# A change to a kernel

A Trainium2 kernel in raw Bass. Each change is traced through the code before it is run; then its result is given, and at the end why.

## The inputs

The reference program's inputs, by name, type and shape:

~~~text
x: float32 [16, 256, 320]
ctx_2048: float32 [16, 256, 512]
fside_S_0: float32 [256]
L0_xattn_Wq: float32 [320, 320]
L0_xattn_Wk: float32 [512, 320]
L0_xattn_Wv: float32 [512, 320]
L0_xattn_Wk_ip: float32 [512, 320]
L0_xattn_Wv_ip: float32 [512, 320]
L0_xattn_Wout: float32 [320, 320]
L0_xattn_bout: float32 [320]
L1_xattn_W_q: float32 [320, 320]
L1_xattn_W_k: float32 [512, 320]
L1_xattn_W_v: float32 [512, 320]
L1_xattn_W_k_ip: float32 [512, 320]
L1_xattn_W_v_ip: float32 [512, 320]
L1_xattn_W_out: float32 [320, 320]
L1_xattn_b_out: float32 [320]
~~~

## The kernel

This version passes the check below. Parts that the changes do not touch are left out, as marked.

~~~python
from contextlib import ExitStack
import concourse.bass as bass
from concourse import mybir
F32 = mybir.dt.float32
F32R = mybir.dt.float32r
I32 = mybir.dt.int32
ALU = mybir.AluOpType
ACT = mybir.ActivationFunctionType
AX = mybir.AxisListType
B, S, C, CD, H, D = 16, 256, 320, 512, 20, 16
T = 256
HG = 4
NGRP = H // HG
SLOT = 32
CK, CC = 112, (0, 112, 208)
TWICE = 3 * CK - C
CO, TWICE_O = (0, 112, 209), 3 * CK - C - 1
MT = [(0, 112), (112, 112), (224, 96)]
OF_GROUP = ((0,), (0, 1), (1,), (1, 2), (2,))
KC = CD // 128
Q_PARTS = (0, 1, 0)
K_PARTS = (0, 0, 1)
KQ, KM = 65, 65
STACKS = 2 * len(Q_PARTS)
LEAD, ROWS = 11, 2
SCALE = float(D) ** -0.5
EPS = 1e-12
ROOT_STEPS, ROOT_SEED = 12, float(0x5f3759df)
NP = 8
S1, G1 = B * H, B * NGRP
# ... lines 31 to 33 left out
N2 = NT - 128
NIP = B * NI
NS, NZ = 4, 6
# ... lines 37 to 49 left out
NORM, ONCE = -9, -6
ROOTS = tuple(range(2 * H, 2 * H + 32, 4))
FILL0, WV0, WO0 = 4 - H, (-7 - H, -3 - H), -8
WQ_IN, WQ_HI, WQ_LO = S1 - 39, S1 - 35, S1 - 34
WK_IN, WK_HI, WK_LO = S1 - 38, S1 - 33, S1 - 32
WV_IN, WV_HI, WV_LO = S1 - 28, S1 - 24, S1 - 23
WO_IN, WO_HI, WO_LO = S1 + 35, S1 + 41, (S1 + 43, S1 + 46, S1 + 49)
MASKS_IN, SMALL = S1 - 21, S1 - 19
ONES_OF = (S1 - 18, S1 + 2)
def of0(t, off):
    b, r = divmod(t - off, H)
    return b + 1 if r == 0 and 0 <= b + 1 < B else None
def of1(t, off):
    return of0(t - S1, off)
def at0(t, name, *at):
    for b in range(B):
        off = LATE0.get(b, AT0).get(name, AT0[name])
        for n in at:
            off = off[n]
        if t == off + H * (b - 1):
            return b
    return None
def slot1(b, name, *at):
    off = LATE1.get(b, AT1).get(name, AT1[name])
    for n in at:
        off = off[n]
    return off
def at1(t, name, *at):
    for b in range(B):
        if t - S1 == slot1(b, name, *at) + H * (b - 1):
            return b
    return None
def both(t, off0, off1):
    return fore(of0(t, off0), of1(t, off1))
def fore(b0, b1):
    return [b for b in (b0, None if b1 is None else B + b1) if b is not None]
def due_group(t, off, lo=0, hi=2 * G1):
    g, r = divmod(t - off, HG)
    return g if r == 0 and lo <= g < hi else None
def stacked(b):
    return 16 * STACKS * b + (16 if b > B else 0)
def mrows(g):
    return 16 * (g // 2 + 1)
class Ring:
    def __init__(self, banks):
        self.banks, self.freed, self.until, self.bank = banks, [None] * len(banks), [T0] * len(banks), {}
    def take(self, key, freed, until, among):
        n = min(range(among), key=lambda i: self.until[i])
        free, self.freed[n], self.until[n] = self.freed[n], freed, until
        self.bank[key] = self.banks[n]
        return self.bank[key], free
def product(e, out, pairs):
    for n, (lhs, rhs) in enumerate(pairs):
        ins = e.matmul(out, lhs, rhs, start=(n == 0), stop=(n == len(pairs) - 1))
    return ins
def product3(e, out, lhs, rhs, cut_l, cut_r, chunks):
    return product(e, out, [(cut_l(lhs[i], c), cut_r(rhs[j], c)) for c in range(chunks) for i, j in ((0, 0), (1, 0), (0, 1))])
def semaphores(nc, ctx, names):
    return {n: ctx.enter_context(nc.semaphore("s_" + n)) for n in names.split()}
def whole(w_dr):
    return w_dr.rearrange("(k p) n -> p k n", p=128)
def build(nc, ctx, a, parts_h, sel_h, rows_h, vall, x1, x1_t, out):
    def tiles(stack):
        def sb(name, shape, dt=F32):
            return stack.enter_context(nc.sbuf_tensor(name, shape, dt))
        def pair(name, shape):
            return sb(name + "H", shape, F32R), sb(name + "L", shape, F32R)
        return sb, pair
    with ExitStack() as raw:
        sb, _ = tiles(raw)
        WQR, WKR, WVR, WOR = ([sb(f"{n}R{i}", [128, k, C]) for i in range(2)] for n, k in (("WQ", 3), ("WK", KC), ("WV", KC), ("WO", 3)))
    sb, pair = tiles(ctx)
    WQ, WK, WV, WO = pair("WQ", [128, 3, C]), pair("WK", [128, KC, C]), pair("WV", [128, KC, C]), pair("WO", [128, 3, C])
    IDENT, MASK, HALF = sb("IDENT", [128, 128]), sb("MASK", [128, 2]), sb("HALF", [128, NIP])
    XT, XTS = sb("XT", [128, 3, S]), pair("XTS", [128, 3, S])
    CT, CTS = sb("CT", [128, KC, T]), pair("CTS", [128, KC, T])
    QKF, PARTS = sb("QKF", [128, 3, 2 * S]), sb("PARTS", [128, 3, 2, 2 * S], F32R)
    QS, KS = sb("QS", [TRK0, H, S], F32R), sb("KS", [TRK0, H, T], F32R)
    MX, MN, NH = sb("MX", [128, 2, 2, 2 * HG]), sb("MN", [128, 2, 2, 4 * HG], F32R), sb("NH", [128, 2, 8 * HG])
    P, PVS = sb("P", [128, NP, 2 * S]), sb("PVS", [128, 2 * S])
    HS, HT, XB = sb("HS", [128, 2, C + 1]), pair("HT", [128, 3, S]), sb("XB", [128, 2, C])
    VB = sb("VB", [128, 2, 2, H, SLOT])
    KIP, RN = sb("KIP", [128, 3, NIP]), sb("RN", [128, 2, NIP])
    ZS = [sb(f"ZS{k}", [128, S]) for k in range(3)]
    with ExitStack() as first:
        sb, pair = tiles(first)
        with ExitStack() as raw:
            WVIR = [raw.enter_context(nc.sbuf_tensor(f"WVIR{i}", [128, KC, C], F32)) for i in range(2)]
        WVI = pair("WVI", [128, KC, C])
        VA, TA, ST = sb("VA", [NT0, 2, H, SLOT]), sb("TA", [128, 2, 2 * S]), sb("ST", [128, 2, 2 * S])
        SN, TMP = sb("SN", [128, 2, 2, NI0]), sb("TMP", [128, 2, 2, NI0])
        G0, TP, TPT, TPM = sb("G0", [NT0, T]), sb("TP", [128, 2, NT0]), sb("TPT", [NT0, S]), sb("TPM", [128, 4, 2])
        ON0 = sb("ON0", [128, 2, 2, 2, H * NV0])
        R1, IPONE = sb("R1", [128, 2, 2, H]), sb("IPONE", [128, H])
        sb("in_fm", [128, 224])
        YT = sb("YT", [128, 3, S])
    with ExitStack() as second:
        sb, pair = tiles(second)
        PH = sb("PH", [128, NS, 2 * S], F32R)
        sb("in_wvi0", [128, 128])
        VMASK, E21 = sb("VMASK", [80, C]), sb("E21", [128, SLOT])
        sb("in_wvi", [128, 32])
        SC, RZ = sb("SC", [128, 3, 2, 80]), sb("RZ", [128, 2, H])
        sb("in_va", [128, 118])
        VIP = sb("VIP", [80, 2, C + 1])
        PM, ZP = sb("PM", [128, 2, 2 * S]), sb("ZP", [128, 2, 2 * S])
        GH, GL = sb("GH", [128, 2, 3, 128], F32R), sb("GL", [128, 2, 3, 128], F32R)
        ZS += [sb(f"ZS{k}", [128, S]) for k in range(3, 5)]
        sb("in_tp", [128, 58])
        ON1, FU, NRM = sb("ON1", [128, 2, 2, H * NV]), sb("FU", [128, 5, 2, 80]), sb("NRM", [128, 4, 2, H])
        PT, FM = sb("PT", [80, S]), sb("FM", [128, 3, 2, H])
    ZS += [PVS[:, S:2 * S]]
    def bank(name):
        return ctx.enter_context(nc.psum_tensor(name, [128, 512], F32))
    NAT = [bank(f"NAT{k}") for k in range(2)]
    TR = [bank(f"TR{k}") for k in range(2)]
    PV = bank("PV")
    ring = Ring([bank(f"MISC{k}") for k in range(2)] + [bank("GP")])
    GP = ring.banks[2]
    def take(key, freed, t, slots=None):
        return ring.take(key, freed, t + (slots or (1.3 if t < S1 else 0.8)), 3 if t < S1 - 2 else 2)
    flat = P[:, :, :].rearrange("p r n -> p (r n)")
    ki_raw, vi_raw = (flat[:, n:n + KC * C].rearrange("p (k n) -> p k n", n=C) for n in (0, KC * C))
    CIP, SQ = (flat[:, n:n + KC * NIP].rearrange("p (k n) -> p k n", n=NIP) for n in (2 * KC * C, 2 * KC * C + KC * NIP))
    ONES, VALL = flat[:, 3072:3200], flat[0:NIP, 3200:3200 + C]
    q = semaphores(nc, ctx, "w_q w_k w_v w_o w_rest sel x_in c_in xn_in spilled0 spilled1 spilled2 stack0 stack1 stack2 stack3 stack4 "
                   "mrow0 mrow1 mxw0 mxw1 store store_t fill clear clear_q w_hi w_lo xt_hi xt_lo ct_hi ct_lo qk qk_f qk_hi qk_lo "
                   "tl tpm texp tp tpt tpts g0 g0s snm sn stm st vm v nat mx nh nm tr sum exp pv pvs ont on "
                   "rec num hs hst ht_hi ht_lo om y yt yts w_cip w_ip once once_s once_q norm rn vall_out "
                   "sel_h clear1 w1_q w1_k w1_v w1_o w1_m w1_hi w1_lo ready pads vfix gr vc gh gl ctn vip_in vip sc tail ph pm gp zp zs "
                   "cmb xl_in g0z fill0 nrm fu fexp tx ptt pt")
    FILLS = 6
    block = ctx.enter_context(nc.Block())
    XL = XT[:, :, :].rearrange("p c s -> p (c s)")[:, 0:2 * C].rearrange("p (a c) -> p a c", c=C)
    def of_v(b):
        return 3 * min(b, B) + 2 * max(b - B, 0)
    def heads_of(b):
        return ON1[:, b % 2, :, :].rearrange("p a (h s) -> p a h s", s=NV)
    def tr_free(e, s):
        if s >= 2:
            e.wait_ge(q["sum"] if s - 2 < S1 else q["exp"], s - 1)
    def root_step(e, b, n):
        z, y, w = NRM[:, 0, :, :], NRM[:, 1, :, :], NRM[:, 2, :, :]
        if n == 0:
            if b == 0:
                e.wait_ge(q["hs"], B)
                e.wait_ge(q["pv"], G1)
            e.wait_ge(q["on"], G1 + NGRP * (b + 1))
            e.tensor_scalar(z, heads_of(b)[:, :, :, D + 5], 1e-30, None, ALU.max).then_inc(q["nrm"], 1)
            return
        e.wait_ge(q["nrm"], ROOT_STEPS * b + n)
        if n == 1:
            e.tensor_scalar(w.bitcast(I32), z.bitcast(I32), 1, None, ALU.logical_shift_right).then_inc(q["nrm"], 1)
        elif n == 2:
            e.tensor_scalar(y.bitcast(I32), w.bitcast(I32), -1.0, ROOT_SEED, ALU.mult, ALU.add).then_inc(q["nrm"], 1)
        elif n % 3 == 0:
            e.tensor_tensor(w, y, z, ALU.mult).then_inc(q["nrm"], 1)
        elif n % 3 == 1:
            e.scalar_tensor_tensor(w, w, -0.5, y, ALU.mult, ALU.mult).then_inc(q["nrm"], 1)
        else:
            e.scalar_tensor_tensor(y, w, 1.5, y, ALU.add, ALU.mult).then_inc(q["nrm"], 1)
    def parts_low(e, b, m):
        mn = MT[m][1]
        e.tensor_tensor(PARTS[0:mn, m, 1, :], QKF[0:mn, m, :], PARTS[0:mn, m, 0, :].bitcast(F32), ALU.subtract).then_inc(q["qk_lo"], 1)
    @block.tensor
    def _(e):
        for t in range(T0, T1):
# ... lines 217 to 236 left out
            if b is not None:
# ... lines 238 to 248 left out
                ins.then_inc(q["stm"], 1)
            s = t + LEAD
            if 0 <= s < 2 * S1:
                b, h = divmod(s, H)
                if s == 0:
                    e.wait_ge(q["w_rest"], 3 * 16)
                    e.wait_ge(q["clear"], 3)
                    e.wait_ge(q["clear_q"], 1)
                if h % HG == 0:
                    e.wait_ge(q[f"stack{h // HG}"], stacked(b + 1))
                if s >= 2:
                    e.wait_ge(q["mx"], s - 1)
                if s >= S1 + 2:
                    e.wait_ge(q["sc"], s - S1 - 1)
                for i in range(2):
                    ins = e.matmul(NAT[s % 2][:, i * T:(i + 1) * T], QS[0:KQ, h, i * 128:(i + 1) * 128],
                                   KS[0:KQ, h, :], start=True, stop=True)
                ins.then_inc(q["nat"], 1)
            s = t
            if 0 <= s < 2 * S1:
                b, h = divmod(s, H)
                if h % HG == 0:
                    e.wait_ge(q[f"mrow{s // HG % 2}"], mrows(s // HG))
                    if b == 0:
                        e.wait_ge(q["sel"], 16)
                tr_free(e, s)
                w, t1 = (TRK0, T) if b < B else (TRK1, NT)
                for i in range(2):
                    t_i = min((i + 1) * 128, t1)
                    ins = e.matmul(TR[s % 2][0:t_i - i * 128, i * S:(i + 1) * S], KS[0:w, h, i * 128:t_i],
                                   QS[0:w, h, :], start=True, stop=True)
                ins.then_inc(q["tr"], 1)
            s = t - 2 - S1
            if 0 <= s < S1:
                b, h = divmod(s, H)
                p, k = b % 2, s % NS
                if s == 0 and ring.freed[2]:
                    e.wait_ge(*ring.freed[2])
                if h == 0:
                    e.wait_ge(q["gl"], 3 * (b + 1))
                e.wait_ge(q["ph"], s + 1)
                if s:
                    e.wait_ge(q["zp"], s)
                p0, p1 = PH[:, k, 0:S], PH[0:N2, k, S:2 * S]
                product(e, GP[:, 0:S], [(GH[:, p, 0, :], p0), (GL[:, p, 0, :], p0)])
                product(e, GP[:, S:2 * S], [(GH[:, p, 1, :], p0), (GL[:, p, 1, :], p0), (GH[0:N2, p, 2, :], p1),
                                            (GL[0:N2, p, 2, :], p1)]).then_inc(q["gp"], 1)
            g = due_group(t, HG + 1, 0, G1)
            if g is not None:
                b, hg = divmod(g, NGRP)
                heads = [(j, HG * hg + j, (HG * g + j) % NP) for j in range(HG)]
                if hg == 0:
                    e.wait_ge(q["v"], 3 * (b + 1))
                e.wait_ge(q["exp"], HG * g + HG)
                if g:
                    e.wait_ge(q["pvs"], g)
                for j, h, r in heads:
                    e.matmul(PV[SLOT * j:SLOT * (j + 1), 0:S], VA[:, b % 2, h, :], P[0:NT0, r, 0:S], start=True, stop=True)
                for i in range(2):
                    for j, h, r in heads:
                        ins = e.matmul(PV[SLOT * j:SLOT * (j + 1), S:2 * S], VB[:, b % 2, i, h, :], P[:, r, i * S:(i + 1) * S],
                                       start=i == 0, stop=i == 1)
                ins.then_inc(q["pv"], 1)
            g = due_group(t, HG + 3, G1)
            if g is not None:
                b, hg = divmod(g - G1, NGRP)
                heads = [(j, HG * hg + j, HG * (g - G1) + j) for j in range(HG)]
                if hg == 0:
                    e.wait_ge(q["v"], of_v(B + b + 1))
                    e.wait_ge(q["vc"], 2 * (b + 1))
                e.wait_ge(q["exp"], HG * g + HG)
                e.wait_ge(q["pvs"], g)
                e.wait_ge(q["zs"], HG * (g - G1) + HG)
                for i in range(2):
                    for j, h, r in heads:
                        e.matmul(PV[SLOT * j:SLOT * (j + 1), 0:S], VB[:, b % 2, i, h, :], P[:, r % NP, i * S:(i + 1) * S],
                                 start=i == 0, stop=False)
                for j, h, r in heads:
                    ins = e.matmul(PV[SLOT * j:SLOT * (j + 1), 0:S], E21[:, :], ZS[r % NZ][:, :], start=False, stop=True)
                ins.then_inc(q["pv"], 1)
            for m, off in enumerate(AT0["k"]):
                b = of0(t, off)
                if b is not None:
                    (m0, mn), k = MT[m], ring.bank["qk", b, m]
                    if m == 0:
                        if b == 0:
                            e.wait_ge(q["w_k"], 32)
                        e.wait_ge(q["c_in"], 16 * (b + 1))
                    product(e, k[0:mn, S:S + NT0], [(WKR[0][:, c, m0:m0 + mn], CT[:, c, 0:NT0]) for c in range(KC)])
                    product(e, k[0:mn, S + NT0:S + T],
                            [(WKR[1][:, c, m0:m0 + mn], CT[:, c, NT0:T]) for c in range(KC)]).then_inc(q["qk"], 1)
            for m, off in enumerate(AT1["k"]):
                b = of1(t, off)
                if b is not None:
                    (m0, mn), k = MT[m], ring.bank["qk", B + b, m]
                    if m == 0:
                        if b == 0:
# ... lines 346 to 389 left out
            for m in range(3):
                for b in both(t, AT0["q"][m], AT1["q"][m]):
                    m0, mn = MT[m]
                    k, free = take(("qk", b, m), (q["qk_hi"], 3 * b + m + 1), t, 2.3 if b < B else 1.8)
                    if free:
                        e.wait_ge(*free)
# ... lines 396 to 413 left out
            if b is not None:
                k, free = take(("g0", b), (q["g0s"], b + 1), t)
                e.wait_ge(*free)
                product(e, k[0:NT0, 0:NI0], [(CT[:, c, 0:NT0], CT[:, c, NT0:T]) for c in range(KC)]).then_inc(q["g0"], 1)
            b = of0(t, AT0["tpt"])
            if b is not None:
# ... lines 420 to 438 left out
            for n, off in enumerate(AT1["v"]):
                b = of1(t, off)
                if b is not None:
                    t0, w_n = ((0, 128), (128, N2))[n]
                    k, free = take(("v", B + b, n), (q["v"], of_v(B + b) + n + 1), t)
                    e.wait_ge(*free)
# ... lines 445 to 447 left out
            for n, off in enumerate(AT1["gr"]):
                b = of1(t, off)
                if b is not None:
                    k, free = take(("gr", b, n), (q["gl"], 3 * b + (2, 3)[n]), t, 1.4)
                    e.wait_ge(*free)
                    if n == 0:
                        product3(e, k[:, 0:T], CTS, CTS, lambda x, c: x[:, c, 0:128], lambda y, c: y[:, c, :], KC).then_inc(q["gr"], 1)
                    else:
                        product3(e, k[0:N2, 0:128], CTS, CTS, lambda x, c: x[:, c, 128:NT], lambda y, c: y[:, c, 128:T], KC).then_inc(q["gr"], 1)
            if t == NORM:
                k, free = take("rnm", (q["rn"], 1), t)
                e.wait_ge(*free)
                e.wait_ge(q["once_q"], 1)
                e.wait_ge(q["fill"], FILLS)
                product(e, k[:, 0:NIP], [(ONES, SQ[:, c, :]) for c in range(KC)]).then_inc(q["norm"], 1)
            if t == ONCE:
                k, free = take("kip", (q["once_s"], 2), t)
                e.wait_ge(*free)
                e.wait_ge(q["w_ip"], 32)
                for m, (m0, mn) in enumerate(MT):
                    ins = product(e, k[0:mn, m * NIP:(m + 1) * NIP], [(ki_raw[:, c, m0:m0 + mn], CIP[:, c, :]) for c in range(KC)])
                ins.then_inc(q["once"], 1)
                k, free = take("vall", (q["once_s"], 3), t)
                e.wait_ge(*free)
                product(e, k[0:NIP, 0:C], [(CIP[:, c, :], vi_raw[:, c, :]) for c in range(KC)]).then_inc(q["once"], 1)
    @block.scalar
    def _(e):
# ... lines 475 to 480 left out
        for t in range(T0, T1):
            s = t + LEAD - 1 - S1
            if 0 <= s < S1:
                b, h = divmod(s, H)
                if s == 0:
                    e.wait_ge(q["pv"], G1 - NGRP)
                if h == 0 and b >= 3:
                    e.wait_ge(q["fu"], 8 * (b - 3) + 2)
                e.wait_ge(q["mx"], S1 + s + 1)
                e.mul(SC[:, b % 3, :, NI * h:NI * h + NI], NAT[s % 2][:, :].rearrange("p (a t) -> p a t", a=2)[:, :, NT:T], SCALE).then_inc(q["sc"], 1)
            g = due_group(t, HG + 4, 0, G1)
            if g is not None:
# ... lines 493 to 496 left out
                e.copy(ON0[:, b % 2, :, :, :].rearrange("p v a (h s) -> p (v a) h s", s=NV0)[:, :, HG * hg:HG * hg + HG, :],
                       ring.bank["on", g][:, :].rearrange("p (v h s) -> p v h s", v=4, s=SLOT)[:, :, :, 0:NV0]).then_inc(q["on"], 1)
            g = due_group(t, HG + 5, G1)
            if g is not None:
# ... lines 501 to 505 left out
                e.wait_ge(q["ont"], g + 1)
                e.copy(heads_of(b)[:, :, HG * hg:HG * hg + HG, :],
                       ring.bank["on", g][:, 0:256].rearrange("p (v h s) -> p v h s", v=2, s=SLOT)[:, :, :, 0:NV]).then_inc(q["on"], 1)
            b = at0(t, "hst")
            if b is not None:
                for i in range(2):
                    if b:
                        e.wait_ge(q["om"], 2 * (b - 1) + i + 1)
                    e.wait_ge(q["hst"], 2 * b + i + 1)
                    e.copy(HT[0][0:CK, :, i * 128:(i + 1) * 128],
                           ring.bank["hst", b, i][0:CK, 0:384].rearrange("p (c q) -> p c q", c=3)).then_inc(q["ht_hi"], 1)
            b = of0(t, AT0["sem"])
            if b is not None:
                if b >= 2:
                    e.wait_ge(q["mx"], H * (b - 1))
                    e.wait_ge(q["sum"], H * (b - 1))
                e.wait_ge(q["snm"], b + 1)
                e.copy(SN[:, b % 2, :, :], ring.bank["sn", b][:, 0:2 * NI0].rearrange("p (a t) -> p a t", a=2)).then_inc(q["sn"], 1)
                e.wait_ge(q["stm"], b + 1)
                e.copy(ST[:, b % 2, :], ring.bank["st", b][:, :]).then_inc(q["st"], 1)
            s = t
            if 0 <= s < 2 * S1:
                if s == 0:
                    e.wait_ge(q["once"], 2)
                    e.wait_ge(q["norm"], 1)
                    e.wait_ge(q["vall_out"], 16)
                if s >= NP and s % HG == 0:
                    e.wait_ge(q["pv"], (s - NP) // HG + 1)
                if s < S1:
                    e.wait_ge(q["sum"], s + 1)
                    e.activation(P[:, s % NP, :], TA[:, s % 2, :], ACT.Exp, scale=SCALE).then_inc(q["exp"], 1)
                else:
                    e.wait_ge(q["tr"], s + 1)
                    e.activation(P[:, s % NP, :], TR[s % 2][:, :], ACT.Exp, scale=SCALE).then_inc(q["exp"], 1)
                    if s - S1 >= NS:
                        e.wait_ge(q["gp"], s - S1 - NS + 1)
                    e.wait_ge(q["exp"], s + 1)
                    e.copy(PH[:, s % NS, :], P[:, s % NP, :]).then_inc(q["ph"], 1)
            for off, lo, hi, width in ((HG + 1, 0, G1, 2 * S), (HG + 3, G1, 2 * G1, S)):
                g = due_group(t, off, lo, hi)
                if g is not None:
                    if g:
                        e.wait_ge(q["ont"], g)
                    e.wait_ge(q["pv"], g + 1)
                    e.copy(PVS[:, 0:width], PV[:, 0:width]).then_inc(q["pvs"], 1)
            for m in range(3):
                for b in both(t, AT0["k"][m], AT1["k"][m]):
                    mn, k, w = MT[m][1], ring.bank["qk", b, m], S + T if b < B else S + NT
                    if b and m == 0:
                        e.wait_ge(q["qk_lo"], 3 * b)
                        if b <= B:
                            e.wait_ge(q["tl"], b)
                        if b == B:
                            e.wait_ge(q["once_s"], 2)
                    if b:
                        e.wait_ge(q[f"spilled{m}"], 32 * b)
                    e.wait_ge(q["qk"], 3 * b + m + 1)
                    if b < B:
                        e.copy(QKF[0:mn, m, 0:w], k[0:mn, 0:w]).then_inc(q["qk_f"], 1)
                        e.copy(PARTS[0:mn, m, 0, 0:w], k[0:mn, 0:w]).then_inc(q["qk_hi"], 1)
                    else:
                        ip = KIP[0:mn, m, NI * (b - B):NI * (b - B) + NI]
                        e.copy(QKF[0:mn, m, w:S + T], ip)
                        e.copy(QKF[0:mn, m, 0:w], k[0:mn, 0:w])
                        e.copy(PARTS[0:mn, m, 0, w:S + T], ip)
                        e.copy(PARTS[0:mn, m, 0, 0:w], k[0:mn, 0:w]).then_inc(q["qk_hi"], 1)
            b = at1(t, "sub")
            if b is not None:
                if b:
                    e.wait_ge(q["fu"], 8 * b)
                e.wait_ge(q["fu"], 8 * b + 4)
                e.activation(FU[:, 4, :, :], FU[:, 3, :, :], ACT.Exp).then_inc(q["fexp"], 1)
            b = at1(t, "ptt")
            if b is not None:
                if b == 0:
                    e.wait_ge(q["store_t"], 48 * B)
                else:
                    e.wait_ge(q["hst"], 2 * (B + b))
                e.wait_ge(q["ptt"], b + 1)
                e.copy(PT[:, :], ring.bank["ptt", b][0:80, 0:S]).then_inc(q["pt"], 1)
            for i in range(2):
                b = at1(t, "hst", i)
                if b is not None:
# ... lines 589 to 592 left out
                    e.copy(HT[0][0:CK, :, i * 128:(i + 1) * 128],
                           ring.bank["hst", b, i][0:CK, 0:384].rearrange("p (c q) -> p c q", c=3)).then_inc(q["ht_hi"], 1)
            for i in range(2):
                b = at0(t, "yt", i)
                if b is not None:
# ... lines 598 to 600 left out
                    e.copy(YT[0:CK, :, i * 128:(i + 1) * 128],
                           ring.bank["yt", b, i][0:CK, 0:384].rearrange("p (c q) -> p c q", c=3)).then_inc(q["yts"], 1)
            for c in range(3):
                for b in both(t, AT0["xts"] + c, AT1["xts"] + c):
# ... lines 605 to 624 left out
            if b is not None:
                k = ring.bank["tl", b]
                if b:
                    e.wait_ge(q["tpt"], b)
# ... lines 629 to 633 left out
            if b is not None:
                e.wait_ge(*((q["stm"], b) if b else (q["g0z"], 1)))
                e.wait_ge(q["g0"], b + 1)
                e.mul(G0[:, NT0:T], ring.bank["g0", b][0:NT0, 0:NI0], 0.5).then_inc(q["g0s"], 1)
            b = of0(t, AT0["tpt"])
            if b is not None:
                e.wait_ge(q["tpt"], b + 1)
                e.copy(TPT[:, :], ring.bank["tpt", b][0:NT0, 0:S]).then_inc(q["tpts"], 1)
            for n, off in enumerate(AT0["v"]):
                b = of0(t, off)
                if b is not None:
# ... lines 645 to 650 left out
                    e.wait_ge(q["vm"], 3 * b + n + 1)
                    src = ring.bank["v", b, n][0:w_n, 0:C].rearrange("p (h d) -> p h d", d=D)
                    if n == 1:
                        e.mul(dst, src, IPONE[:, 0:1]).then_inc(q["v"], 1)
                    else:
                        e.copy(dst, src).then_inc(q["v"], 1)
            for n, off in enumerate(AT1["v"]):
                b = of1(t, off)
                if b is not None:
# ... lines 660 to 665 left out
                    e.wait_ge(q["vm"], of_v(B + b) + n + 1)
                    e.copy(VB[0:w_n, b % 2, n, :, 0:D], ring.bank["v", B + b, n][0:w_n, 0:C].rearrange("p (h d) -> p h d", d=D)).then_inc(q["v"], 1)
            for n, off in enumerate(AT1["gr"]):
                b = of1(t, off)
                if b is not None:
# ... lines 671 to 679 left out
                    if n == 0:
                        e.copy(GH[:, p, 0, :], k[:, 0:128]).then_inc(q["gh"], 1)
                        e.mul(GH[:, p, 1, 0:N2], k[:, 128:NT], 2.0).then_inc(q["gh"], 1)
                    else:
                        e.copy(GH[0:N2, p, 2, 0:N2], k[0:N2, 0:N2]).then_inc(q["gh"], 1)
            if t == WV0[0]:
                e.wait_ge(q["w_v"], 32)
# ... lines 687 to 693 left out
            if t == ONCE:
# ... lines 695 to 698 left out
                e.wait_ge(q["once"], 2)
                e.copy(VALL, ring.bank["vall"][0:NIP, 0:C]).then_inc(q["once_s"], 1)
            if t == WQ_HI:
                e.wait_ge(q["w1_q"], 48)
# ... lines 703 to 715 left out
    def _(e):
# ... lines 717 to 725 left out
        for t in range(T0, T1):
# ... lines 727 to 730 left out
            for n, off in enumerate(AT1["gl"]):
                b = of1(t, off)
                if b is not None:
# ... lines 734 to 737 left out
                    if n == 0:
                        e.tensor_tensor(GL[:, p, 0, :], k[:, 0:128], GH[:, p, 0, :].bitcast(F32), ALU.subtract).then_inc(q["gl"], 1)
                        e.scalar_tensor_tensor(GL[:, p, 1, 0:N2], k[:, 128:NT], 2.0, GH[:, p, 1, 0:N2].bitcast(F32), ALU.mult,
                                               ALU.subtract).then_inc(q["gl"], 1)
                    else:
                        e.tensor_tensor(GL[0:N2, p, 2, 0:N2], k[0:N2, 0:N2], GH[0:N2, p, 2, 0:N2].bitcast(F32), ALU.subtract).then_inc(q["gl"], 1)
            for i in range(2):
                for b in fore(at0(t, "htl"), at1(t, "htl", i)):
# ... lines 746 to 751 left out
            for i in range(2):
                for b in fore(at0(t, "y", i), at1(t, "y", i)):
# ... lines 754 to 759 left out
                    e.wait_ge(q["om"], 2 * b + i + 1)
                    e.tensor_tensor(x[:, i, :], ring.bank["om", b, i][:, 0:C], x[:, i, :], ALU.add).then_inc(q["y"], 1)
            s = t + LEAD
            if 0 <= s < 2 * S1:
# ... lines 764 to 768 left out
                if s >= 2:
                    e.wait_ge(q["mx"], s - 1)
                e.wait_ge(q["nat"], s + 1)
                if s < S1:
                    e.tensor_reduce(MX[:, g % 2, 0, 2 * j:2 * j + 2], v[:, :, 0:NT0], AX.X, ALU.max)
                    if h == 0:
                        e.wait_ge(q["sn"], b + 1)
                    for i in range(2):
                        ins = e.tensor_tensor_reduce(TMP[:, k, i, :], v[:, i, NT0:T], SN[:, b % 2, i, :], 1.0, -3.0e38, ALU.add, ALU.max,
                                                     MX[:, g % 2, 1, 2 * j + i:2 * j + i + 1])
                    ins.then_inc(q["mx"], 1)
                else:
                    e.tensor_reduce(MX[:, g % 2, 0, 2 * j:2 * j + 2], v[:, :, 0:NT], AX.X, ALU.max).then_inc(q["mx"], 1)
            g = due_group(t, HG - LEAD)
            if g is not None:
                p, n = g % 2, 2 if g < G1 else 1
                top = MX[:, p, 0:n, :].rearrange("p n c -> p (n c)")
                if g >= 2:
                    e.wait_ge(q["nm"], g - 1)
                e.wait_ge(q["mx"], HG * g + HG)
                e.tensor_scalar(MN[:, p, 0, 0:8 * n], top, -1.0, None, ALU.mult).then_inc(q["nh"], 1)
            g = due_group(t, HG - LEAD + 2)
            if g is not None:
                p = g % 2
# ... lines 793 to 795 left out
                e.transpose(NH[:, p, :], MN[:, p, :, :].rearrange("p n c -> p (n c)").bitcast(F32)).then_inc(q["nm"], 1)
            g = due_group(t, HG - LEAD + 1)
            if g is not None:
                p, n = g % 2, 2 if g < G1 else 1
                top = MX[:, p, 0:n, :].rearrange("p n c -> p (n c)")
                e.wait_ge(q["nh"], 2 * g + 1)
                e.scalar_tensor_tensor(MN[:, p, 1, 0:8 * n], top, -1.0, MN[:, p, 0, 0:8 * n].bitcast(F32), ALU.mult, ALU.subtract).then_inc(q["nh"], 1)
            for n in range(ROOT_STEPS // 2):
                b = at1(t, "rs", 0, n)
# ... lines 805 to 807 left out
            if b is not None:
                if b == 0:
                    e.wait_ge(q["hs"], B)
                    e.wait_ge(q["pv"], G1)
                else:
                    e.wait_ge(q["tx"], b)
                e.wait_ge(q["on"], G1 + NGRP * (b + 1))
                e.reciprocal(RZ[:, :, :], heads_of(b)[:, :, :, D]).then_inc(q["cmb"], 1)
            F = [FU[:, k, :, :].rearrange("p a (h n) -> p a h n", n=4) for k in range(5)]
            b = at1(t, "inv")
            if b is not None:
                e.wait_ge(q["nrm"], ROOT_STEPS * (b + 1))
                e.wait_ge(q["cmb"], 2 * b + 1)
                e.scalar_tensor_tensor(NRM[:, 3, :, :], RZ[:, :, :], 1.0 / EPS, NRM[:, 1, :, :], ALU.mult, ALU.min).then_inc(q["cmb"], 1)
            b = at1(t, "f0")
            if b is not None:
# ... lines 824 to 826 left out
                e.tensor_tensor(F[0], heads_of(b)[:, :, :, D + 1:D + 5], NRM[:, 3, :, :].unsqueeze(3).broadcast_to([128, 2, H, 4]),
                                ALU.mult).then_inc(q["fu"], 1)
            b = at1(t, "f2")
            if b is not None:
                e.wait_ge(q["sc"], H * (b + 1))
                e.wait_ge(q["fu"], 8 * b + 1)
                e.tensor_tensor(FU[:, 2, :, :], FU[:, 0, :, :], SC[:, b % 3, :, :], ALU.add).then_inc(q["fu"], 1)
                e.wait_ge(q["fu"], 8 * b + 2)
                e.tensor_reduce(FM[:, 0, :, :], F[2], AX.X, ALU.max).then_inc(q["fu"], 1)
            b = at1(t, "sub")
            if b is not None:
# ... lines 838 to 848 left out
            if b is not None:
                e.wait_ge(q["fu"], 8 * b + 6)
                for i in range(2):
                    e.scalar_tensor_tensor(F[1][:, i, :, :], F[4][:, i, :, :], MASK[:, i:i + 1], FM[:, 2, i, :].unsqueeze(2).broadcast_to([128, H, 4]),
                                           ALU.mult, ALU.mult).then_inc(q["fu"], 1)
            b = at1(t, "tx")
            if b is not None:
                e.wait_ge(q["hst"], 2 * (B + b))
                e.tensor_tensor(HS[:, :, 0:C].rearrange("p a (h d) -> p a h d", d=D), heads_of(b)[:, :, :, 0:D],
                                RZ[:, :, :].unsqueeze(3).broadcast_to([128, 2, H, D]), ALU.mult).then_inc(q["tx"], 1)
            b = of1(t, AT1["ctn"])
            if b is not None:
                if b == 0:
                    e.wait_ge(q["rn"], 3)
                e.wait_ge(q["c_in"], 16 * (B + b + 1))
                e.tensor_tensor(CT[:, :, NT:T], CT[:, :, NT:T], RN[:, 1, NI * b:NI * b + NI].unsqueeze(1).broadcast_to([128, KC, NI]),
                                ALU.mult).then_inc(q["ctn"], 1)
            s = t
            if 0 <= s < S1:
                b, h = divmod(s, H)
                if h == 0:
                    e.wait_ge(q["st"], b + 1)
                if s >= 2:
                    e.wait_ge(q["exp"], s - 1)
                e.wait_ge(q["tr"], s + 1)
                ins = e.tensor_tensor(TA[:, s % 2, :], TR[s % 2][:, :], ST[:, b % 2, :], ALU.add)
                if s >= S1 - 2:
                    ins.then_inc(q["tail"], 1)
                    e.wait_ge(q["tail"], s - S1 + 3)
                    ins = e.memset(TR[s % 2][96:128, S:2 * S], 0.0)
                ins.then_inc(q["sum"], 1)
            s = t - 2 - S1
            if 0 <= s < S1:
                if s >= 2:
                    e.wait_ge(q["zs"], s - 1)
                e.wait_ge(q["pm"], s + 1)
                e.wait_ge(q["gp"], s + 1)
                e.tensor_tensor(ZP[:, s % 2, :], GP[:, :], PM[:, s % 2, :], ALU.mult).then_inc(q["zp"], 1)
            for n in range(ROOT_STEPS // 2):
                b = at1(t, "rs", 1, n)
                if b is not None:
                    root_step(e, b, 2 * n + 1)
            s = t - 1 - S1
            if 0 <= s < S1:
                if s >= 2:
                    e.wait_ge(q["zp"], s - 1)
                e.wait_ge(q["ph"], s + 1)
                e.scalar_tensor_tensor(PM[:, s % 2, :], P[:, (S1 + s) % NP, :], 2.0, PH[:, s % NS, :].bitcast(F32), ALU.mult,
                                       ALU.subtract).then_inc(q["pm"], 1)
            b = of0(t, AT0["num"])
            if b is not None:
                if b:
                    e.wait_ge(q["hs"], b)
                e.wait_ge(q["on"], NGRP * (b + 1))
                for v in range(2):
                    e.reciprocal(R1[:, v, :, :], ON0[:, b % 2, v, :, :].rearrange("p a (h s) -> p a h s", s=NV0)[:, :, :, D]).then_inc(q["rec"], 1)
                e.wait_ge(q["rec"], 4 * b + 2)
                for i in range(2):
                    e.tensor_scalar(R1[:, 1, i, :], R1[:, 1, i, :], MASK[:, i:i + 1], None, ALU.mult).then_inc(q["rec"], 1)
            b = of0(t, AT0["tl"])
            if b is not None:
                lg = ring.bank["tl", b][:, 0:2 * NT0].rearrange("p (a t) -> p a t", a=2)
                if b:
                    e.wait_ge(q["tp"], b)
                e.wait_ge(q["tl"], b + 1)
                e.tensor_reduce(TPM[:, 0, :], lg, AX.X, ALU.max, negate=True).then_inc(q["tpm"], 1)
                e.wait_ge(q["tpm"], 3 * b + 1)
                e.tensor_scalar(TPM[:, 1, :], TPM[:, 0, :], SCALE, None, ALU.mult).then_inc(q["tpm"], 1)
            b = of0(t, AT0["norm"])
            if b is not None:
                e.wait_ge(q["texp"], b + 1)
                e.reciprocal(TPM[:, 3, :], TPM[:, 2, :]).then_inc(q["tpm"], 1)
                e.wait_ge(q["tpm"], 3 * b + 3)
                e.tensor_tensor(TP[:, :, :], TP[:, :, :], TPM[:, 3, :].unsqueeze(2).broadcast_to([128, 2, NT0]),
                                ALU.mult).then_inc(q["tp"], 1)
            if t == FILL0:
                e.wait_ge(q["fill0"], 2)
# ... lines 926 to 941 left out
            if t == NORM:
                e.wait_ge(q["norm"], 1)
                e.tensor_copy(RN[:, 0, :], ring.bank["rnm"][:, 0:NIP]).then_inc(q["rn"], 1)
            if t == ROOTS[-1] + 4:
                e.wait_ge(q["once_q"], 1 + len(ROOTS))
                e.tensor_scalar(RN[:, 0, :], RN[:, 1, :], EPS, 2.0, ALU.max, ALU.mult).then_inc(q["rn"], 1)
                e.wait_ge(q["rn"], 2)
                e.reciprocal(RN[:, 1, :], RN[:, 0, :]).then_inc(q["rn"], 1)
            for p, slot in enumerate(ONES_OF):
                if t == slot:
# ... lines 952 to 954 left out
                    e.wait_ge(q["vfix"], 3 * p + 2)
                    e.memset(VB[96:N2, p, 1, :, D:D + 1], 1.0).then_inc(q["vfix"], 1)
            if t == S1 - LEAD + 1:
                e.wait_ge(q["stm"], B)
                e.wait_ge(q["sn"], B)
                for x in (GH, GL):
                    e.memset(x[:, :, 1, N2:128].bitcast(F32), 0.0).then_inc(q["pads"], 1)
                    e.memset(x[:, :, 2, N2:128].bitcast(F32), 0.0).then_inc(q["pads"], 1)
    @block.gpsimd
    def _(e):
# ... lines 965 to 967 left out
        for t in range(T0, T1):
            s = t - 2 - S1
            if 0 <= s < S1:
# ... lines 971 to 974 left out
                if s >= NZ:
                    e.wait_ge(q["pv"], G1 + (s - NZ) // HG + 1)
                e.wait_ge(q["zp"], s + 1)
                e.tensor_tensor(ZS[s % NZ][:, :], ZP[:, s % 2, 0:S], ZP[:, s % 2, S:2 * S], ALU.add).then_inc(q["zs"], 1)
            for m in range(3):
                for b in both(t, AT0["k"][m], AT1["k"][m]):
# ... lines 981 to 985 left out
            if b is not None:
                e.wait_ge(q["rec"], 4 * b + 4)
                for v in range(2):
                    x = ON0[:, b % 2, v, :, :].rearrange("p a (h s) -> p a h s", s=NV0)[:, :, :, 0:D]
                    e.tensor_tensor(x, x, R1[:, v, :, :].unsqueeze(3).broadcast_to([128, 2, H, D]), ALU.mult).then_inc(q["num"], 1)
                o = ON0[:, b % 2, :, :, :].rearrange("p v a (h s) -> p v a h s", s=NV0)
                if b:
# ... lines 993 to 1012 left out
            if b is not None:
                if b == 0:
                    e.wait_ge(q["w1_m"], 16)
                e.wait_ge(q["vip_in"], 16 * (b + 1))
                e.tensor_tensor(VIP[:, b % 2, 0:C], VIP[:, b % 2, 0:C], VMASK[:, :], ALU.mult).then_inc(q["vip"], 1)
            if t == NORM:
                e.wait_ge(q["w_cip"], 16)
                e.tensor_tensor(SQ, CIP, CIP, ALU.mult).then_inc(q["once_q"], 1)
            for n, slot in enumerate(ROOTS):
                if t == slot:
# ... lines 1023 to 1053 left out
    def _(e):
        def load_x(b):
            for c, c0 in enumerate(CC):
                src = a["x_t"][b, c0:c0 + CK, :] if b < B else x1_t[b - B, c0:c0 + CK, :]
                e.dma_start(XT[0:CK, c, :], src).then_inc(q["x_in"], 16)
        def load_ctx(b):
            e.dma_start(CT[:, :, :], a["ctx_t"][b % B].rearrange("(k q) t -> q k t", q=128)).then_inc(q["c_in"], 16)
        def load_rows(dst, w, sem):
            for c, c0 in enumerate(CC):
                e.dma_start(dst[TWICE * (c // 2):CK, c, :], w[c0 + TWICE * (c // 2):c0 + CK, :]).then_inc(sem, 16)
        def load_out(dst, w, bias, sem):
            for c, c0 in enumerate(CC):
                e.dma_start(dst[TWICE_O * (c // 2):CK - c // 2, c, :], w[c0 + TWICE * (c // 2):c0 + CK, :]).then_inc(sem, 16)
            e.dma_start(dst[CK - 1:CK, 2, :], bias).then_inc(sem, 16)
        def spill(b, m):
            m0, mn = MT[m]
            e.wait_ge(q["qk_lo"], 3 * b + m + 1)
            for i in range(2):
                e.dma_start(parts_h[b % 2, i, :, m0:m0 + mn, :].rearrange("j r t -> r j t"),
                            PARTS[0:mn, m, :, i * S:(i + 1) * S].bitcast(F32)).then_inc(q[f"spilled{m}"], 16)
        def stack(b, hg):
            h0, h1 = HG * hg, HG * hg + HG
            for r in range(len(Q_PARTS)):
                for i, dst, parts in ((0, QS, Q_PARTS), (1, KS, K_PARTS)):
                    e.dma_start(dst[16 * r:16 * r + 16, h0:h1, :].bitcast(F32),
                                parts_h[b % 2, i, parts[r], D * h0:D * h1, :].rearrange("(h d) t -> d h t", d=D)).then_inc(q[f"stack{hg}"], 16)
# ... lines 1080 to 1101 left out
        for t in range(T0, T1):
# ... lines 1103 to 1182 left out
            if b is not None:
                e.wait_ge(q["xt_lo"], 3 * (B + b))
                e.wait_ge(q["store_t"], 48 * min(b + (12 if b < 4 else 11), B))
                load_x(B + b)
            b = of0(t, AT0["c_in"])
# ... lines 1188 to 1215 left out
def program(nc, a, out):
    x1 = nc.dram_tensor("x1", (B, S, C), F32, kind="Internal").ap()
    x1_t = nc.dram_tensor("x1_t", (B, C, S), F32, kind="Internal").ap()
    parts = nc.dram_tensor("qk_parts", (2, 2, 2, C, S), F32, kind="Internal").ap()
    sel = nc.dram_tensor("row_sel", (6, T), F32, kind="Internal").ap()
    rows = nc.dram_tensor("max_rows", (2, 32, 128), F32, kind="Internal").ap()
    vall = nc.dram_tensor("v_ip", (B * 4, C), F32, kind="Internal").ap()
    with ExitStack() as ctx:
        build(nc, ctx, a, parts, sel, rows, vall, x1, x1_t, out)
def kernel(**inputs):
# ... lines 1226 to 1247 left out
    for name, v in arr.items():
        arrays[f"in_{name}"] = v
        args[name] = nc.dram_tensor(f"in_{name}", v.shape, mybir.dt.from_np(v.dtype), kind="ExternalInput").ap()
    out = nc.dram_tensor("out_0", (B, S, C), F32, kind="ExternalOutput").ap()
# ... lines 1252 to 1255 left out
~~~

## The check

Each version is built for the chip and then run in the instruction-level simulator with its race detector on. The run must end, and the outputs must be finite and agree with the reference within bounds. A version can fail by a data race, a semaphore race, a deadlock, NaN or inf, wrong values, a read of memory that it has not written, or a refusal by the build. The simulator fills memory that was never written with NaN and refuses most reads of bytes that still belong to an earlier tile. The race detector takes semaphore waits and drains, with what follows from them, as order. Queue order serves between TensorE's matmuls and transposes, except in the row-tile case below; on another engine it does not order a compute instruction's write after an earlier compute instruction's read, whatever the distance. It also counts as data races, when nothing orders them, two engines on one PSUM bank and 32-partition quadrant, reads included; two matmuls from different row tiles of one tiling mode into one bank and quadrant; and two Pool instructions in which different Q7 cores both read or both write the same 16 partitions, the cores being counted from each operand's start partition. A wait on an engine's compute instruction covers its earlier compute instructions. Most reads of SBUF or PSUM bytes last written under another tensor's name are refused, padding included.

## Change 1, to the kernel above

~~~diff
--- before.py
+++ after.py
@@ -165,7 +165,8 @@
     TR = [bank(f"TR{k}") for k in range(2)]
     PV = bank("PV")
     ring = Ring([bank(f"MISC{k}") for k in range(2)] + [bank("GP")])
-    GP = ring.banks[2]
+    def gp_bank(s):
+        return (NAT + [ring.banks[2]])[max(s - S1 + LEAD, -1) % 3]
     def take(key, freed, t, slots=None):
         return ring.take(key, freed, t + (slots or (1.3 if t < S1 else 0.8)), 3 if t < S1 - 2 else 2)
     flat = P[:, :, :].rearrange("p r n -> p (r n)")
@@ -287,11 +288,18 @@
                 if h == 0:
                     e.wait_ge(q["gl"], 3 * (b + 1))
                 e.wait_ge(q["ph"], s + 1)
-                if s:
-                    e.wait_ge(q["zp"], s)
+                if s < S1 - LEAD:
+                    if s:
+                        e.wait_ge(q["zp"], s)
+                elif s < S1 - LEAD + 2:
+                    e.wait_ge(q["mx"], s + S1 + LEAD - 1)
+                    e.wait_ge(q["sc"], s + LEAD - 1)
+                else:
+                    e.wait_ge(q["zp"], s - 2)
+                g = gp_bank(s)
                 p0, p1 = PH[:, k, 0:S], PH[0:N2, k, S:2 * S]
-                product(e, GP[:, 0:S], [(GH[:, p, 0, :], p0), (GL[:, p, 0, :], p0)])
-                product(e, GP[:, S:2 * S], [(GH[:, p, 1, :], p0), (GL[:, p, 1, :], p0), (GH[0:N2, p, 2, :], p1),
+                product(e, g[:, 0:S], [(GH[:, p, 0, :], p0), (GL[:, p, 0, :], p0)])
+                product(e, g[:, S:2 * S], [(GH[:, p, 1, :], p0), (GL[:, p, 1, :], p0), (GH[0:N2, p, 2, :], p1),
                                             (GL[0:N2, p, 2, :], p1)]).then_inc(q["gp"], 1)
             g = due_group(t, HG + 1, 0, G1)
             if g is not None:
@@ -883,7 +891,7 @@
                     e.wait_ge(q["zs"], s - 1)
                 e.wait_ge(q["pm"], s + 1)
                 e.wait_ge(q["gp"], s + 1)
-                e.tensor_tensor(ZP[:, s % 2, :], GP[:, :], PM[:, s % 2, :], ALU.mult).then_inc(q["zp"], 1)
+                e.tensor_tensor(ZP[:, s % 2, :], gp_bank(s)[:, :], PM[:, s % 2, :], ALU.mult).then_inc(q["zp"], 1)
             for n in range(ROOT_STEPS // 2):
                 b = at1(t, "rs", 1, n)
                 if b is not None:
~~~

### Trace

1. The diff in order.
 - Hunk 1 drops the name `GP` and adds `gp_bank(s)`, which picks among NAT0, NAT1 and the ring's third bank.
 - Hunk 2 changes the PE waits before the GP product (`zp`, or `mx` and `sc`) and sends both halves of the product to `g`.
 - Hunk 3 makes the `ZP` multiply on Vector read `gp_bank(s)`.
 - No tensor or semaphore is added. SBUF and PSUM totals do not move.

2. Bank choice. `S1 = 16*20 = 320` and `LEAD = 11`, so the index is `max(s-309, -1) % 3`. For s = 0..308 it is `-1 % 3 = 2`, the old bank. Then 309→NAT0, 310→NAT1, 311→GP, 312→NAT0, and so on up to 319→`10 % 3 = 1`, NAT1. PE and Vector use the same function. The local `g` on PE is reassigned by the `due_group` call that follows, so nothing stale is read. In the printed lines no use of the name `GP` remains.

3. Is NAT free at s = 309 and 310? The last `NAT[s % 2]` writers are 638 (NAT0, t = 627) and 639 (NAT1, t = 628). s = 309 waits `mx >= 309+320+11-1 = 639`, which covers the Vector reduce of 638, and `sc >= 319`, which covers the ScalarE read at local index 318. s = 310 waits `mx >= 640` and `sc >= 320`. Both readers are finished in both cases, so no bank conflict arises there.

4. Reuse among the three banks. s = 311 takes GP, last read by ZP 308, and `zp >= 309` covers it. s = 312 takes NAT0, read by ZP 309, and waits `zp >= 310`. s = 319 takes NAT1, read by ZP 316, and waits `zp >= 317`. PE writes therefore never meet the Vector read of the same bank.

5. Accumulation. The first product opens with start on columns 0..255 and is complete before the second start on columns 256..511 clears the bank's bits. The PSUM page of the Trainium skill says that clearing touches bits, not data, so the first half survives. All outputs are fp32 on 128 partitions in one bank. The operands are the same as before.

6. Could the new waits deadlock? PE at t = 632 waits `ph >= 311`, issued by ScalarE at t = 630. The SC copy for local 319 sits earlier on that queue, at t = 629, and itself waits `mx >= 640`. The new `mx` and `sc` waits add no later dependence than `ph` already did. The weaker `zp` wait cannot create a cycle.

7. What else did `zp >= s` on PE order? It also bounded how far PE, and ScalarE behind it, could run ahead of Vector. The buffers to test are `P`, `PH`, `PM`, `ZP` and `ZS`. `PM` and `ZP` are written by Vector with its own waits on `zp` and `zs`. The `ZS` write waits on `pv`. `P` and `PH` remain.

8. `P`: exp at 632 overwrites slot 0, read by PM 304. ScalarE waits `pv >= (632-8)//4+1 = 157`. Group 156 on PE waited `zs >= 4*76+4 = 308`, hence ZP 307, which waited `pm >= 308`. PM 304 to 307 are finished. `P` stays ordered.

9. `PH` has `NS = 4` slots and two readers, the GP matmul and Vector's `PM` line reading `PH[:, s % NS, :]`. ScalarE's write for local index j waits `gp >= j-3`, which covers the matmul reader j-4. Does anything cover the Vector reader PM j-4?

10. In the old code, take j = 104, which overwrites the slot that PM 100 reads. ScalarE waits `tr >= 425`, the TR matmul of PE iteration 424. The PE queue reached it after iteration 423, whose GP product s = 101 waited `zp >= 101`. ZP 100 had waited `pm >= 101`, so PM 100 was finished. The cover came from the GP wait of index j-3, `zp >= j-3`, followed by PE program order and the `tr` wait. The new code keeps this while j-3 <= 308, that is up to j = 311.

11. Now j = 312, ScalarE iteration 632, writing PH slot 0; PM 308 reads slot 0.
 - `tr >= 633` comes from PE iteration 632. `mx` 639 is Vector iteration 627, whose latest earlier PM is 305.
 - The last PE `zp` wait is GP 308's `zp >= 308`. It proves ZP 307, which Vector issues at iteration 629 before PM 308 in that same iteration, so PM 308 is not covered.
 - `gp >= 309` covers matmul 308, which waited the same `zp >= 308`.
 - `pv >= 157` gives `zs >= 308`, again only ZP 307.
 - `exp` waits are ScalarE's own.

 No printed chain reaches PM 308.

12. j = 313 needs PM 309. GP 310 waits on `mx` and `sc` in place of `zp`, and the best printed proof is still ZP 307. j = 314 needs PM 310; GP 311 waits `zp >= 309`, proving ZP 308. j = 316 needs PM 312; `pv >= 158` gives `zs >= 312`, proving ZP 311, and GP 313 waits `zp >= 311`. j = 319 needs PM 315; GP 316 waits `zp >= 314`, proving ZP 313. By these waits alone, every write from 312 to 319 lacks its order by one or more steps.

13. Could an epilogue or ring wait on a left-out line supply the order? Several slot tables and `fu` or ring waits are left out. Those events come at scattered slots of a batch, so they likely do not order all eight consecutive overwrites. The printed lines between `wait_ge(q["tr"], s + 1)` and the `PH` copy wait only on `tr`, `gp` and `exp`.

14. Weighing. The bank rotation, the NAT handover and the deadlock question close. The `PH` overwrite by ScalarE against Vector's `PM` read lost its order with the deeper `zp` slack. It is a write after read on SBUF across two engines, reported whether or not the timing makes the values wrong. Wrong values would need ScalarE actually to overtake Vector, so that comes second. The forecast is a data race on `PH` in the last eight heads.

Verdict before the run: it fails with a data race (chance of passing: 9 in 100).

### Result

The version failed with a data race.

~~~text
RaceCondition: Single-core race (core 0)
WRITE(PH) without proper synchronization with prior op READ(PH) which is DVE instruction #4007, but this WRITE is only synchronized with DVE instructions through #4005.
Prior Instruction I-29733 : DVE TensorScalarPtr wait:S[s_ph]>=309 out=[dt.float32@PM_set:[[1024, 128], [1, 512]]] in=[dt.float32@P_set+2048:[[4096, 128], [1, 512]], 2, dt.float32@PH_set:[[2048, 128], [1, 512]]] op0=AluOpType.mult reverse0=False op1=AluOpType.subtract reverse1=False apply_transpose=False is_tensor_scalar_addr=False is_scalar_tensor_tensor=True is_tensor_tensor_scan=False negate_second_output=False  update:S[s_pm]++1
Current Instruction I-21040 : ACT TensorCopy wait:S[s_exp]>=633 out=[dt.float32r@PH_set:[[2048, 128], [1, 512]]] in=[dt.float32@P_set:[[4096, 128], [1, 512]]]  update:S[s_ph]++1
~~~

## Trying a fix

Step 11 found this: the DVE read waiting `s_ph>=309` is PM 308, #4007; the ACT copy waiting `s_exp>=633` is local 312, covered only through #4005. ScalarE must await PM j-4 itself; the `gp` guard at the copy serves every j without restoring PE's `zp` wait.

~~~diff
--- before.py
+++ after.py
@@ -548,4 +548,5 @@
                     if s - S1 >= NS:
                         e.wait_ge(q["gp"], s - S1 - NS + 1)
+                        e.wait_ge(q["pm"], s - S1 - NS + 1)
                     e.wait_ge(q["exp"], s + 1)
                     e.copy(PH[:, s % NS, :], P[:, s % NP, :]).then_inc(q["ph"], 1)
~~~

For local j, `pm >= j-3` proves PM j-4, the last Vector reader of the slot, including all of 312 to 319. That PM sits in Vector iteration 317+j, three before ScalarE's 320+j, and the old `zp` chain demanded an even later instruction, so a deadlock is unlikely. `P`, `PM`, `ZP` and the PSUM banks stay covered. No space is added. The remaining risk is a dependence on the old slack in left-out lines. Chance of passing: 89 in 100.

The patched version passed the check.

The run confirms that the wait on `pm` closes the reported race and opens no new one in the simulator; the patched version was not run on a chip. The patch cures the fault and keeps the bank rotation. It gives up only ScalarE's freedom to pass PM j-4; for j up to 311 it repeats order that was already there. By the printed chain, a wait `pm >= s` on PE before each GP product would also serve, so ScalarE need not hold the wait itself, as the try put it; that variant was not run.

## Why change 1 failed

The rule is in the check above: a write needs order after another engine's earlier read of the same bytes, from semaphore waits or drains and what follows from them. Before the change, GP 309 waited `zp >= 309`. That proved ZP 308, which had waited for PM 308, and PE order with ScalarE's `tr` wait carried the proof to the copy.

A chip is exposed too: the Trainium skill's architecture overview says engines run in parallel and order only through semaphores, calling unsynchronized access to the same memory a real hazard. A late Vector could read head 312's data in PM 308. Whether it would on a given chip was not run.

The trace in hindsight. The forecast was right. Steps 10 and 11 decided it and hold: one gives the old cover, the other the pair that the message reports. Step 13 rested on left-out lines and partly on a guess about what they might supply; the message settles that for head 312. The patched version settles the doubts of steps 3, 4 and 6 in the simulator, since it keeps the NAT handover, the three-bank rotation and their waits. It does not test step 8 alone, since the added `pm` waits also order ScalarE's later `P` writes after Vector's `PM` reads; step 8 rests on its printed chain. Step 12's heads 313 to 319 are not confirmed by the run, as the message names one race only.

To carry over. When a wait is relaxed or removed, list every buffer whose reuse was ordered through that wait, directly or through a chain, and for each slot check that every earlier reader and writer on every engine is still ordered before the next write, as with `PH`, read by both the GP matmul and Vector's `PM` line.
